# A change to a kernel

A Trainium2 kernel in Tile. Each change is traced through the code before it is run; then its result is given, and at the end why.

## The inputs

The reference program's inputs, by name, type and shape:

~~~text
x: float32 [64, 32, 256]
ctx_512: float32 [64, 257, 64]
L0_xattn_Wq: float32 [256, 256]
L0_xattn_Wkv_expand: float32 [512, 64]
L0_xattn_Wout: float32 [256, 256]
L0_attn_g_norm: float32 [256]
L0_attn_Wq: float32 [256, 2048]
L0_attn_Wkv: float32 [256, 256]
L0_attn_Wout: float32 [2048, 256]
L0_attn_g_out: float32 [256]
L0_ffn_Wr: float32 [16, 256]
L0_ffn_br: float32 [16]
L0_ffn_W1: float32 [1024, 256]
L0_ffn_W2: float32 [256, 1024]
L1_xattn_Wq: float32 [2048, 256]
L1_xattn_w_kc_q: float32 [16, 128, 192]
L1_xattn_w_kc_kv: float32 [16, 128, 64]
L1_xattn_W_qr: float32 [16, 192, 64]
L1_xattn_W_kr: float32 [16, 64, 64]
L1_xattn_Wo: float32 [256, 2048]
L1_attn_Wq: float32 [16, 256, 16]
L1_attn_bq: float32 [16, 16]
L1_attn_Wk: float32 [4, 256, 16]
L1_attn_bk: float32 [4, 16]
L1_attn_Wv: float32 [4, 256, 16]
L1_attn_bv: float32 [4, 16]
L1_ffn_router_w: float32 [256, 8]
L1_ffn_gate_w: float32 [8, 256, 512]
L1_ffn_up_w: float32 [8, 256, 512]
L1_ffn_down_w: float32 [8, 512, 256]
~~~

## The kernel

This version passes the check below. Parts that the changes do not touch are left out, as marked.

~~~python
from contextlib import ExitStack
import concourse.bass as bass
import concourse.tile as tile
from concourse import mybir
from concourse._compat import with_exitstack
F32 = mybir.dt.float32
AF = mybir.ActivationFunctionType
ALU = mybir.AluOpType
AX = mybir.AxisListType
PSUM = bass.MemoryType.PSUM
P = 128
B, S, D = 64, 32, 256
NT = B * S // P
NG = NT // 4
KC = D // P
NKV, DC = 257, 64
NH = 16
NE = 8
NS = NT + NE - 1
NR = NE * B * S + NE * P
DP = D + 4
FE = 3072
# ... lines 23 to 29 left out
def bc(ap, axis, n):
    shape = list(ap.shape)
    shape.insert(axis, n)
    return ap.unsqueeze(axis).to_broadcast(shape)
@with_exitstack
def perceiver_kernel(ctx: ExitStack, tc: tile.TileContext, a: dict, out: bass.AP):
    nc = tc.nc
    const = ctx.enter_context(tc.tile_pool(name="const", bufs=1))
    xtp = ctx.enter_context(tc.tile_pool(name="xtp", bufs=2))
    xnp = ctx.enter_context(tc.tile_pool(name="xnp", bufs=4))
    small = ctx.enter_context(tc.tile_pool(name="small", bufs=4))
    dram = ctx.enter_context(tc.tile_pool(name="dram", bufs=1, space=bass.MemoryType.DRAM))
    wc = ExitStack()
    wab = ExitStack()
    wd = ExitStack()
    wcp = wc.enter_context(tc.tile_pool(name="wcp", bufs=1, side="right"))
    wabp = wab.enter_context(tc.tile_pool(name="wabp", bufs=1, side="right"))
    wa = ExitStack()
    wap = wa.enter_context(tc.tile_pool(name="wap", bufs=1, side="right"))
    def weight(pool, name, shape):
        return pool.tile(shape, F32, name=name)
    def sm(name, shape):
        return small.tile(shape, F32, tag=name.split("_")[0], name=name)
    cst = const.tile([P, C_N], F32, name="cst")
    xf = [const.tile([P, DP], F32, tag=f"x{t}", name=f"x{t}") for t in range(NT)]
    xs = [x[:, :D] for x in xf]
    for t in range(4):
        nc.sync.dma_start(xs[t], a["x"][t * P : (t + 1) * P, :])
# ... lines 58 to 75 left out
        src_ = a["ctxa"].rearrange("d (t c) -> d t c", c=P)[:, 4 * g : 4 * g + 4, :]
        nc.sync.dma_start(ctxa[0:DC, 4 * g : 4 * g + 4, :], src_)
        nc.sync.dma_start(ctxa[DC:P, 4 * g : 4 * g + 4, 0:64], src_[:, :, 64:P])
    load_ctxa(0)
    a_o = weight(wap, "a_o", [P, KC, D])
# ... lines 81 to 90 stand in the diff
    m8 = cst[:, C_M8 : C_M8 + 8]
    m4 = cst[:, C_M4 : C_M4 + 4]
    caus = cst[:, C_CAUS : C_CAUS + S]
    desc = cst[:, C_DESC : C_DESC + 16]
    pad = const.tile([P, DP], F32, name="pad")
    def write_pad(n_):
        nc.vector.memset(pad, 0.0)
        nc.vector.memset(pad[:, D : D + 1], 2.0 * B * S)
        r0 = n_ * NE * P
        nc.sync.dma_start(
            srt[r0 : r0 + NE * P].rearrange("(j p) c -> p j c", p=P), bc(pad, 1, NE)
        )
    srt = dram.tile([NR, DP], F32, name="srt")
# ... lines 104 to 111 left out
    def rstd_of(mv, n, name, power=False):
        if power:
            rs = sm(f"lnr_{name}", [P, n])
            nc.gpsimd.tensor_scalar(rs, mv[:, :, 1], EPS, None, ALU.add)
            nc.gpsimd.tensor_tensor(rs, rs, mhalf[:, 0:n], ALU.pow)
            return rs
        ve = sm(f"lnv_{name}", [P, n])
        nc.vector.tensor_scalar_add(ve, mv[:, :, 1], EPS)
        sd = sm(f"lns_{name}", [P, n])
        nc.scalar.activation(sd, ve, AF.Sqrt)
        rs = sm(f"lnr_{name}", [P, n])
        nc.vector.reciprocal(rs, sd)
        return rs
    def stats(mv_slot, src, name):
        st = sm(f"lnb_{name}", [P, 6])
        nc.vector.bn_stats(st, src)
        nc.vector.bn_aggr(mv_slot, st)
    def ln_scale(mv, name, twice=False, power=False):
        rs = rstd_of(mv, 4, name, power)
        if twice:
            v2 = sm(f"lnw_{name}", [P, 4, 2])
            nc.vector.tensor_tensor(v2[:, :, 1], mv[:, :, 1], rs, ALU.mult)
            nc.vector.tensor_tensor(v2[:, :, 1], v2[:, :, 1], rs, ALU.mult)
            rs2 = rstd_of(v2, 4, f"{name}b", power)
            nc.vector.tensor_tensor(rs2, rs2, rs, ALU.mult)
            rs = rs2
        sh = sm(f"lnh_{name}", [P, 4])
        nc.vector.scalar_tensor_tensor(sh, mv[:, :, 0], -1.0, rs, ALU.mult, ALU.mult)
        return rs, sh
    def ln_out(x_, rs, sh, i, name, act=False):
        y = xnp.tile([P, D], F32, tag="xn", name=f"xn_{name}_{i}")
# ... lines 143 to 156 left out
    def ln_group(g, name, twice=False, act=False, power=False):
        mv = sm(f"lnm_{name}{g}", [P, 4, 2])
# ... lines 159 to 162 left out
    def norm(g, part, name, mvs, lat):
# ... lines 164 to 171 left out
        else:
            if part == 2:
                mv, rs = mvs[g]
# ... lines 175 to 180 left out
    def transposed(xn, ps, g, name, gain=None):
        xT = xtp.tile([P, KC, 512], F32, tag="xT", name=f"xT_{name}{g}")
        for k in range(KC):
            tp = ps.tile([P, 512], F32, tag="mm", name=f"tp_{name}{g}_{k}")
# ... lines 185 to 193 left out
    def transposed_part(xn, xT, ps, k, name):
        tp = ps.tile([P, 512], F32, tag="mm", name=f"tp_{name}_{k}")
# ... lines 196 to 212 left out
    def heads_on_partitions(s, ps, t, work, name):
        pt = ps.tile([P, 512], F32, tag="PT", name=f"ptp_{name}{t}")
        sf = s.rearrange("p h k -> p (h k)")
        for c in range(4):
            nc.tensor.transpose(pt[:, c * P : (c + 1) * P], sf[:, c * P : (c + 1) * P], ident)
        pT = work.tile([P, 4, P], F32, tag="pT", name=f"pT_{name}{t}")
        nc.scalar.copy(pT.rearrange("p c q -> p (c q)"), pt)
        return pT
# ... lines 221 to 251 left out
    mbp = mbw.enter_context(tc.tile_pool(name="mbp", bufs=8))
# ... lines 253 to 259 left out
        xT = latT[g]
# ... lines 261 to 264 left out
            kv_ps = ps.tile([P, D], F32, tag="mm", name=f"kvp{g}_{i}")
# ... lines 266 to 286 left out
        kT_ps = ps.tile([P, 512], F32, tag="mm", name=f"kTp{g}")
# ... lines 288 to 292 left out
    with tc.tile_pool(name="wA", bufs=2) as work, tc.tile_pool(
        name="psA", bufs=1, space=PSUM
    ) as ps1, tc.tile_pool(
        name="psA2", bufs=2, space=PSUM
    ) as ps2, tc.manual_schedule(engines={mybir.EngineType.PE}):
# ... lines 298 to 305 left out
        feats, sc, vals, turned, ctxo = {}, {}, {}, {}, {}
        def group(g, part):
# ... lines 308 to 313 left out
            if part == 0:
                feats[g][2] = transposed(lat.pop(g), ps2, g, "a")
            qT, kd, xT = feats[g]
            for o in range(KC):
                osl = slice(o * P, (o + 1) * P)
                if part == 1:
                    q_ps = ps2.tile([P, 512], F32, tag="mm", name=f"qa{g}_{o}")
# ... lines 321 to 324 left out
                    nc.scalar.copy(qT[:, o, :], q_ps)
                if part == 2:
                    k_ps = ps2.tile([P, 512], F32, tag="mm", name=f"ka{g}_{o}")
# ... lines 328 to 341 left out
        def score(t):
            g, i = divmod(t, 4)
            qT, kd, _ = feats[g]
            s_ps = ps1.tile([P, 4, 512], F32, tag="S", name=f"S_a{t}")
            scores(s_ps, qT, kd, i)
            sc[t] = softmax_rows(s_ps, t, work, "a")
        def power(t):
            nc.scalar.activation(sc[t], sc[t], AF.Exp)
        def share(t):
            s = sc[t]
            su = sm(f"su_a{t}", [P, NH])
            nc.vector.tensor_reduce(su, s, AX.X, ALU.add)
# ... lines 354 to 359 stand in the diff
            for jj in range(2):
                for z in range(2):
                    zs = slice(64 * z, 64 * z + 64)
                    for r in range(4):
                        nc.tensor.matmul(
                            v_ps[z][32 * r : 32 * r + 32, jj * D : (jj + 1) * D],
                            ctxa[zs, t, jj * S : (jj + 1) * S],
                            a_kv[zs, D : 2 * D],
                            start=True,
                            stop=True,
                            tile_position=(64 * z, 32 * r),
                        )
            for z in range(2):
                for jj in range(2):
                    nc.vector.tensor_tensor(
                        vd[:, 2 * z + jj],
                        v_ps[z][:, jj * D : (jj + 1) * D].rearrange(
                            "p (c h d) -> p c h d", c=4, h=4
                        ),
                        bc(bc(m4, 2, 16), 1, 4),
                        ALU.mult,
                    )
        def gather(t):
            pT, vd = turned.pop(t), vals.pop(t)
            o_ps = ps1.tile([P, KC, P], F32, tag="o", name=f"oa{t}")
            for j in range(4):
                for c in range(4):
                    p0 = 64 * (c % 2)
                    nc.tensor.matmul(
                        o_ps[p0 : p0 + 64, c // 2, j * S : (j + 1) * S],
                        vd[:, j, c].rearrange("p h d -> p (h d)"),
                        pT[:, c, j * S : (j + 1) * S],
# ... lines 392 to 395 left out
            nc.scalar.copy(oT, o_ps)
            if 2 <= t < 10:
                z, h4 = divmod(t - 2, 4)
# ... lines 399 to 409 left out
        def project(t):
            oT = ctxo.pop(t)
            y_ps = ps1.tile([P, D], F32, tag="o", name=f"ya{t}")
# ... lines 413 to 417 left out
        warm = ps2.tile([P, 256], F32, tag="mm", name="warm")
        zero = work.tile([P, 256], F32, tag="s", name="zero")
        nc.vector.memset(zero, 0.0)
        for _ in range(18):
# ... lines 422 to 461 left out
    def choose_turn(g, ps, work):
        xn = choice[g]
        xT = choice[g] = work.tile([P, KC, 512], F32, tag="xTr", name=f"xTr{g}", bufs=1)
        for k in range(KC):
            tp = ps.tile([P, 512], F32, tag="mm", name=f"tpr{g}_{k}")
# ... lines 467 to 472 left out
    def choose_blocks(g, ps, work):
        xT = choice[g]
        lg = work.tile([P, 4, 16], F32, tag="lg", name=f"lgc{g}", bufs=1)
        l_ps = ps.tile([P, 4, 16], F32, tag="mm", name=f"lpc{g}")
# ... lines 477 to 490 left out
        su = sm(f"suc_{g}", [P, 4])
# ... lines 492 to 516 left out
        mT_ps = ps.tile([16, 512], F32, tag="mm", name=f"mTp{g}")
# ... lines 518 to 540 left out
    def output(g, hs, i, ps, tag):
        y_ps = ps.tile([P, D], F32, tag=tag, name=f"yc{g}_{i}")
# ... lines 543 to 599 left out
    with tc.tile_pool(name="wB", bufs=2) as work, tc.tile_pool(
        name="psB", bufs=1, space=PSUM
    ) as ps1, tc.tile_pool(name="psB2", bufs=2, space=PSUM) as ps2, tc.manual_schedule(
        engines={
# ... lines 604 to 608 left out
    ):
# ... lines 610 to 640 left out
            q_ps = ps2.tile([P, 2, 256], F32, tag="mm", name=f"qb{pair}_{h2}")
# ... lines 642 to 662 left out
        def similar(t):
# ... lines 664 to 666 left out
            s_ps = ps1.tile([P, 512], F32, tag="S", name=f"Sb{t}")
# ... lines 668 to 688 left out
        def scale(t):
            s_ps, rq = sims[t]
            nc.vector.reciprocal(rq, rq)
            pT = sims[t] = work.tile([P, 512], F32, tag="pT", name=f"pTb{t}")
            nc.vector.tensor_tensor(pT, s_ps, rq, ALU.mult)
        def power(t):
            nc.scalar.activation(sims[t], sims[t], AF.Exp)
        def share(t):
            pT = sims[t]
# ... lines 698 to 702 left out
        def gather(t):
            g, i = divmod(t, 4)
            kv, pT = keys[g][1], sims.pop(t)
            oT = ctxo[t] = work.tile([P, NH, P], F32, tag="oT", name=f"oTb{t}", bufs=1)
            av = [ps1.tile([P, 512], F32, tag="W", name=f"avb{t}_{j}", bufs=4) for j in range(4)]
            for j in range(4):
                jsl = slice(j * S, (j + 1) * S)
                nc.tensor.matmul(av[j], kv[jsl, i, P:], pT[jsl, :], start=True, stop=True)
            for j in range(4):
                jsl = slice(j * S, (j + 1) * S)
                avr = av[j].rearrange("p (h q) -> p h q", h=NH)
                if j % 2 == 0:
                    nc.vector.tensor_copy(oT[:, :, jsl], avr)
                else:
                    nc.scalar.copy(oT[:, :, jsl], avr)
        def project(t):
            oT = ctxo.pop(t)
            y_ps = outs[t] = ps1.tile([P, D], F32, tag="y", name=f"yb{t}")
# ... lines 721 to 724 left out
        def norm_stats(t):
            mv = sm(f"lnm_bo{t}", [P, 1, 2])
# ... lines 727 to 732 left out
        def norm_out(t):
            y_ps, mv, sd = outs.pop(t)
# ... lines 735 to 746 left out
        AHEAD = 10
        fetch(0, work)
        keys_norm(1)
        for n_ in range(AHEAD):
# ... lines 751 to 783 left out
        def spread(g):
            mb = []
            for f in range(8):
                mb.append(mbp.tile([P, 512], F32, tag="mb", name=f"mb{g}_{f}"))
# ... lines 788 to 793 left out
        for f, (slot, place) in enumerate(
            ((13, 2), (13, 3), (14, 0), (14, 1), (14, 2), (14, 3), (15, 0), (15, 1))
        ):
            at(slot, place, lambda f=f: ff_hidden(f))
        for i, (slot, place) in enumerate(((15, 2), (15, 3), (16, 0), (16, 1))):
# ... lines 799 to 801 left out
        for t in range(NT + 1):
            parts = [AHEAD + 4 * t + z for z in range(4)]
# ... lines 804 to 849 left out
    w1 = wd1.enter_context(tc.tile_pool(name="wD1", bufs=1))
    with tc.tile_pool(name="wC", bufs=2) as work, tc.tile_pool(
        name="psC", bufs=2, space=PSUM
    ) as ps2, tc.manual_schedule(
        engines={mybir.EngineType.PE, mybir.EngineType.Activation}
    ):
# ... lines 856 to 975 left out
        xT = xT_c1
# ... lines 977 to 979 left out
        for g in range(1, NG):
            hs = []
            for f in range(8):
                hs.append(work.tile([P, 512], F32, tag="h", name=f"hc{g}_{f}", bufs=9))
                hidden(g, f, xT, mb[f], hs[f], ps2, "h")()
            if g == 1:
                mb = spread(2)
                xn = ln_group(2, "c", power=True)
# ... lines 988 to 990 left out
            if g == 3:
                xn = ln_group(0, "d", power=True)
# ... lines 993 to 998 left out
            for i in range(4):
                output(g, hs, i, ps2, "y")
                if (g, i) == (1, 1):
                    xT = transposed(xn, ps2, 2, "c")
# ... lines 1003 to 1007 left out
                if g == 3 and i == 0:
                    latT[0] = transposed(xn, ps2, 0, "d")
# ... lines 1010 to 1019 left out
    with mbw, wd1:
        wd.close()
        wc.close()
        wep = ctx.enter_context(tc.tile_pool(name="wep", bufs=1, side="right"))
        with tc.tile_pool(name="wD", bufs=2) as work, tc.tile_pool(
            name="psD", bufs=1, space=PSUM
# ... lines 1026 to 1032 stand in the diff
                e_w.tile([P, 4, 4, 4, NH + 1], F32, name=f"vde{z}", bufs=1) for z in range(3)
            ]
            def e_values():
                for vd_ in vd:
                    nc.gpsimd.memset(vd_, 0.0)
# ... lines 1038 to 1040 left out
            def e_bias(t):
                x4 = xs[t].rearrange("p (c h d) -> p c h d", c=4, h=4)
                bv = vec[:, V_BV : V_BV + DC].rearrange("p (c d) -> p c d", c=4)
                nc.gpsimd.tensor_tensor(x4, x4, bc(bv, 2, 4), ALU.add)
# ... lines 1045 to 1048 left out
                    xtp.tile([P, KC, 512], F32, tag="xT", name=f"xT_e{g}"),
                )
            def e_features(g, part, o, ps):
# ... lines 1052 to 1054 left out
                q_ps = ps.tile([P, 512], F32, tag="mm", name=f"qe{g}_{o}_{part}")
# ... lines 1056 to 1076 left out
            NB = B
# ... lines 1078 to 1121 left out
            def score(b):
                ct = rot[b // 4][0]
                qT = queries[b // 8]
                probs[b] = pb = work.tile([P, 2, 2, NKV], F32, tag="pp", name=f"pp{b}", bufs=3)
                for u in range(2):
                    s_ps = ps2.tile([P, 2, 512], F32, tag="S", name=f"Sd{b}_{u}")
                    for hh in range(2):
                        hs = slice(64 * hh, 64 * hh + 64)
# ... lines 1130 to 1138 left out
                    pp = pb[:, u]
# ... lines 1140 to 1158 left out
            def turn(b):
                pT = work.tile([P, 2, 512], F32, tag="pT", name=f"pTd{b}")
                for c in range(2):
                    pt = ps2.tile([P, 512], F32, tag="PT", name=f"pt{b}_{c}")
# ... lines 1163 to 1178 left out
            def gather(b):
                t, j = divmod(b, 4)
                if j == 0:
                    ctxo[t] = work.tile([P, 8, P], F32, tag="co", name=f"co{t}")
                na, (pT, o_ps) = rot[t][1], probsT.pop(b)
                for c in range(2):
                    for hh in range(2):
                        nc.tensor.matmul(
                            o_ps[64 * hh : 64 * hh + 64, 0, :],
                            na[:, j, c, :],
                            pT[:, c, hh * 256 : (hh + 1) * 256],
                            start=(c == 0),
                            stop=(c == 1),
                        )
                nc.vector.tensor_copy(
                    ctxo[t][:, :, j * S : (j + 1) * S],
                    o_ps[:, 0, :].rearrange("p (r q) -> p r q", r=8),
                )
            def project(t):
                co = ctxo.pop(t)
                y_ps = ps1.tile([P, D], F32, tag="mm", name=f"yd{t}")
# ... lines 1200 to 1221 left out
                        latT[g] = xtp.tile([P, KC, 512], F32, tag="xT", name=f"xT_d{g}")
# ... lines 1223 to 1237 left out
            for b in range(NB + 2):
# ... lines 1239 to 1260 left out
                if b == 16:
# ... lines 1262 to 1276 left out
                    for z, v0 in enumerate((V_BQ, V_BK)):
# ... lines 1278 to 1289 left out
    fwp = ctx.enter_context(tc.tile_pool(name="fwp", bufs=1))
    fw = fwp.tile([P, NE * FE], F32, name="fw")
    def load_expert(e, n_):
        key, k_ = (("f_wg", KC), ("f_wu", KC), ("f_wd", 4))[n_]
        c0 = e * FE + n_ * 1024
        nc.vector.memset(fw[:, c0 : c0 + 1], 0.0)
        nc.sync.dma_start(
            fw[:, c0 : c0 + 1024].rearrange("p (k i) -> p k i", k=k_),
            a[key][e].rearrange("(k p) i -> p k i", p=P),
        )
    w1 = ctx.enter_context(tc.tile_pool(name="wF1", bufs=1))
# ... lines 1301 to 1314 left out
    ntile = numbers("ntile", [[1, NS]], 0, NS)
    token = numbers("token", [[P, NT]], 1, NT)
    base = numbers("base", [[B * S, NE]], 0, NE)
    oh = w1.tile([P, NT, NE], F32, name="oh")
    cum = w1.tile([P, NT + 1, NE], F32, name="cum")
    nc.vector.memset(cum[:, 0, :], 0.0)
    done = w1.tile([P, NE], F32, name="done")
    nc.vector.memset(done, 0.0)
# ... lines 1323 to 1359 stand in the diff
        for i in range(n_):
            nc.tensor.transpose(
                tp[:, i * P : (i + 1) * P], xn[i][:, k * P : (k + 1) * P], ident
            )
        nc.scalar.copy(xT[:, k, :], tp)
    def route(ts, ps, tag):
        n_, t0 = len(ts), ts[0]
        xT = rows.pop(ts)[1]
        l_ps = ps.tile([P, n_, NE], F32, tag=tag, name=f"lpf{t0}")
        for i in range(n_):
            for k in range(KC):
                nc.tensor.matmul(
                    l_ps[:, i, :],
                    xT[:, k, i * P : (i + 1) * P],
                    f_r[:, k, :],
                    start=(k == 0),
                    stop=(k == KC - 1),
                )
        rt = sm(f"rtf_{t0}", [P, n_, NE])
        nc.scalar.activation(rt, l_ps, AF.Exp, scale=-1.0)
        nc.vector.tensor_scalar_add(rt, rt, 1.0)
        nc.vector.reciprocal(rt, rt)
        mx = sm(f"mxf_{t0}", [P, n_])
        nc.vector.tensor_reduce(mx, rt, AX.X, ALU.max)
        nc.vector.tensor_tensor(rt, rt, bc(mx, 2, NE), ALU.is_equal)
        nc.vector.tensor_tensor(rt, rt, bc(desc[:, 0:NE], 1, n_), ALU.mult)
        m2 = sm(f"m2f_{t0}", [P, n_])
        nc.vector.tensor_reduce(m2, rt, AX.X, ALU.max)
        nc.vector.tensor_tensor(oh[:, t0 : t0 + n_, :], rt, bc(m2, 2, NE), ALU.is_equal)
        for i, t in enumerate(ts):
            nc.vector.tensor_add(cum[:, t + 1, :], cum[:, t, :], oh[:, t, :])
            nc.gpsimd.tensor_copy(xf[t][:, D + 1 : D + 2], mx[:, i : i + 1])
    def places(ts, ps, tag):
        n_ = len(ts)
        gs = slice(ts[0], ts[0] + n_)
        rank = ps.tile([P, n_ * NE], F32, tag=tag, name=f"rank{ts[0]}")
        nc.tensor.matmul(
            rank, tri, oh[:, gs, :].rearrange("p t e -> p (t e)"), start=True, stop=False
        )
        nc.tensor.matmul(
            rank, one, cum[:, gs, :].rearrange("p t e -> p (t e)"), start=False, stop=True
        )
        sl = sm(f"slr_{ts[0]}", [P, n_, NE])
        nc.vector.tensor_tensor(
            sl, rank.rearrange("p (t e) -> p t e", e=NE), bc(base, 1, n_), ALU.add
        )
        nc.vector.tensor_tensor(sl, sl, oh[:, gs, :], ALU.mult)
        slf = sm(f"slf_{ts[0]}", [P, n_])
        nc.vector.tensor_reduce(slf, sl, AX.X, ALU.add)
        for i, t in enumerate(ts):
            place[t] = slf[:, i : i + 1]
    def send(t):
        nc.vector.tensor_copy(slots[:, t : t + 1], place.pop(t))
        d = nc.gpsimd.indirect_dma_start(
            out=srt,
            out_offset=bass.IndirectOffsetOnAxis(ap=slots[:, t : t + 1], axis=0),
            in_=xf[t],
            in_offset=None,
        ).ins
# ... lines 1419 to 1426 stand in the diff
        n_t = w1.tile([P, NE, NT], F32, tag="n_t", name=f"n_t{n_tok}")
        nc.vector.tensor_tensor(
            n_t, bc(cnt, 2, NT), bc(n128 if last else n128e, 1, NE), ALU.is_gt
# ... lines 1430 to 1436 stand in the diff
        L = NE - 1
        te = w1.tile([P, n, L], F32, tag="te", name=f"te{n_tok}")
        nc.vector.tensor_tensor(
            te, bc(ntile[:, 0:n], 2, L), bc(upto[:, 0:L], 1, n), ALU.is_ge
        )
        tef = w1.tile([P, n], F32, tag="tef", name=f"tef{n_tok}")
        nc.vector.tensor_reduce(tef, te, AX.X, ALU.add)
        tei = w1.tile([P, n], I32, name=f"tei{n_tok}")
        nc.vector.tensor_scalar_mul(tef, tef, float(FE))
# ... lines 1446 to 1459 stand in the diff
        rowi = w1.tile([P, n], I32, name=f"rowi{n_tok}")
        nc.vector.tensor_copy(rowi, row)
        if not last:
            nc.vector.tensor_scalar(upto, upto, float(n), 0.0, ALU.subtract, ALU.max)
            nc.vector.tensor_sub(left, left, upto)
            nc.vector.tensor_scalar_max(left, left, 0.0)
            nc.vector.tensor_add(done, done, left)
# ... lines 1467 to 1479 stand in the diff
            if g >= NG or part == 3:
                return []
            if part == 0:
                e_group_start(g)
# ... lines 1484 to 1487 left out
            return [lambda o=o: e_features(g, part, o, ps2) for o in range(KC)]
        def bias(g, part):
            for i in range(2 * part, 2 * part + 2):
                e_bias(4 * g + i)
# ... lines 1492 to 1498 stand in the diff
            nc.scalar.activation(sc[t], sc[t], AF.Exp)
        def values(t):
            g, i = divmod(t, 4)
            v_ps = ps1.tile([P, 4, DC], F32, tag="v", name=f"ve{t}")
            for j in range(4):
                for k in range(KC):
                    for r in range(4):
                        nc.tensor.matmul(
                            v_ps[32 * r : 32 * r + 32, j, :],
                            feats[g][2][:, k, i * P + j * S : i * P + (j + 1) * S],
                            e_v[:, k, :],
                            start=(k == 0),
                            stop=(k == KC - 1),
                        )
            return v_ps
        def place_values(t, v_ps):
            for r in range(4):
                rs = slice(32 * r, 32 * r + 32)
                dst = vd[t % 3][rs].rearrange("p j c h d -> p (j c) h d")[:, :, r, :NH]
                src = v_ps[rs].rearrange("p j (c d) -> p (j c) d", c=4)
                if r == 0:
                    nc.vector.tensor_copy(dst, src)
                else:
                    nc.scalar.copy(dst, src)
        def gather(t):
            pT = turned.pop(t)
            o_ps = ps1.tile([P, NH, NH + 1], F32, tag="o", name=f"oe{t}")
            for c in range(4):
                for j in range(4):
                    nc.tensor.matmul(
                        o_ps[j * S : (j + 1) * S, 4 * c : 4 * c + 4, :],
                        pT[:, c, j * S : (j + 1) * S],
                        vd[t % 3][:, j, c].rearrange("p h d -> p (h d)"),
                        start=True,
                        stop=True,
                    )
            ri = sm(f"ri_e{t}", [P, NH])
            nc.vector.reciprocal(ri, o_ps[:, :, NH])
            on = work.tile([P, D], F32, tag="on", name=f"one{t}", bufs=1)
            nc.vector.tensor_tensor(
# ... lines 1539 to 1558 stand in the diff
        power(0)
# ... lines 1560 to 1750 stand in the diff
    c[:, C_ID : C_ID + P] = np.eye(P)
    c[:, C_BLK : C_BLK + P] = (p[:, None] // S) == (p[None, :] // S)
    c[:, C_M8 : C_M8 + 8] = (p[:, None] // 16) == np.arange(8)
    c[:, C_M4 : C_M4 + 4] = (p[:, None] // S) == np.arange(4)
# ... lines 1755 to 1757 left out
    inv = f(1.0) / np.power(f(10000.0), np.arange(0, DC, 2, dtype=f) / f(DC), dtype=f)
    fr = np.arange(NKV, dtype=f)[:, None] * inv[None, :]
    sin = np.repeat(np.sin(fr), 2, axis=-1)
    cos = np.repeat(np.cos(fr), 2, axis=-1)
# ... lines 1762 to 1773 left out
def kernel(**inputs):
# ... lines 1775 to 1778 left out
    ctx = i["ctx_512"]
# ... lines 1780 to 1787 left out
    vecs[:, V_BK : V_BK + KC] = np.repeat(i["L1_attn_bk"], 4, axis=0).reshape(KC, P).T
    ctxn = np.zeros((B, NKV + 1, DC), dt)
    ctxn[:, :NKV] = ctx
    arrays = {
# ... lines 1792 to 1794 left out
        "x": i["x"].reshape(B * S, D),
        "ctxa": ctx[:, :S, :].transpose(2, 0, 1).reshape(DC, B * S),
        "ctxT": ctx[:, _key_order(np), :].transpose(2, 0, 1),
# ... lines 1798 to 1831 left out
~~~

## The check

Each version is built for the chip and then run in the instruction-level simulator with its race detector on. The run must end, and the outputs must be finite and agree with the reference within bounds. A version can fail by a data race, a semaphore race, a deadlock, NaN or inf, wrong values, a read of memory that it has not written, or a refusal by the build. The simulator fills memory that was never written with NaN and refuses most reads of bytes that still belong to an earlier tile. Tile gives a tile its slot at its first write; tiles of one tag take their slots in the order in which the code first writes them, while other ready work may be reordered; a deadlock over slots is found when the kernel is built.

## Change 1, to the kernel above

~~~diff
--- before.py
+++ after.py
@@ -81,10 +81,14 @@
     nc.sync.dma_start(a_o, a["a_woT"].rearrange("(k p) o -> p k o", p=P))
     vec = const.tile([P, V_N], F32, name="vec")
     nc.sync.dma_start(vec, a["vecs"])
-    for t in range(4, NT):
+    for t in range(4, 8):
         nc.sync.dma_start(xs[t], a["x"][t * P : (t + 1) * P, :])
     for g in range(1, NG):
         load_ctxa(g)
+    def load_x(g, sign):
+        for t in range(4 * g, 4 * g + 4):
+            nc.gpsimd.tensor_copy(xs[t][:, 0:1], sign[:, 0:1])
+            nc.sync.dma_start(xs[t], a["x"][t * P : (t + 1) * P, :])
     nc.sync.dma_start(cst[:, C_COST:], a["consts"][:, C_COST:])
     ident = cst[:, C_ID : C_ID + P]
     blk = cst[:, C_BLK : C_BLK + P]
@@ -354,6 +358,8 @@
             ri = sm(f"ri_a{t}", [P, NH])
             nc.vector.reciprocal(ri, su)
             nc.gpsimd.tensor_tensor(s, s, bc(ri, 2, S), ALU.mult)
+            if t < 2:
+                load_x(2 + t, su)
         def values(t):
             vd = vals[t] = work.tile([P, 4, 4, 4, NH], F32, tag="vd", name=f"vda{t}", bufs=3)
             v_ps = [ps2.tile([P, 512], F32, tag="mm", name=f"va{t}_{z}") for z in range(2)]
@@ -1026,7 +1032,7 @@
         ) as ps1, tc.tile_pool(
             name="psD2", bufs=2, space=PSUM
         ) as ps2, tc.manual_schedule(engines={mybir.EngineType.PE}):
-            we0 = ExitStack()
+            we0 = ctx.enter_context(ExitStack())
             e_w = we0.enter_context(tc.tile_pool(name="wE0", bufs=2, side="right"))
             feats = {}
             vd = [
@@ -1323,37 +1329,41 @@
     slots = w1.tile([P, NT], mybir.dt.uint32, name="slots")
     for t in range(NT):
         nc.gpsimd.tensor_copy(xf[t][:, D : D + 1], token[:, t : t + 1])
+    ROUTED = ((0, 1, 2, 3),) + tuple((t, t + 1) for t in range(4, NT, 2))
     rows = {}
     sent = []
     loads = []
     place = {}
     def route_stats(t):
-        g, i = divmod(t, 4)
-        if i == 0:
-            rows[g] = sm(f"lnf_{g}", [P, 4, 2])
-        stats(rows[g][:, i, :], xs[t], f"f{t}")
-    def route_norm(ts):
-        g, i0 = divmod(ts[0], 4)
+        ts = next(ts for ts in ROUTED if t in ts)
+        if t == ts[0]:
+            rows[ts] = sm(f"lnf_{t}", [P, 4, 2])
+        stats(rows[ts][:, t - ts[0], :], xs[t], f"f{t}")
+        if t == ts[-1]:
+            route_scale(ts)
+    def route_scale(ts):
         n_ = len(ts)
-        mv = rows[g][:, i0 : i0 + n_, :]
-        sc2 = sm(f"lnq_f{ts[0]}", [P, 4, 2])
+        mv = rows[ts][:, 0:n_, :]
+        sc2 = rows[ts] = sm(f"lnq_f{ts[0]}", [P, 4, 2])
         rs = rstd_of(mv, n_, f"f{ts[0]}", True)
         nc.gpsimd.tensor_copy(sc2[:, :n_, 0], rs)
         nc.gpsimd.tensor_tensor(rs, rs, mv[:, :, 0], ALU.mult)
         nc.gpsimd.tensor_scalar(sc2[:, :n_, 1], rs, -1.0, None, ALU.mult)
-        rows[ts] = []
+        for i, t in enumerate(ts):
+            nc.gpsimd.tensor_copy(xf[t][:, D + 2 : DP], sc2[:, i, :])
+    def route_norm(ts):
+        sc2, rows[ts] = rows[ts], []
         for i, t in enumerate(ts):
             y = xnp.tile([P, D], F32, tag="xn", name=f"xn_f{t}")
             nc.scalar.activation(
                 y, xs[t], AF.Identity, scale=sc2[:, i, 0:1], bias=sc2[:, i, 1:2]
             )
             rows[ts].append(y)
-            nc.gpsimd.tensor_copy(xf[t][:, D + 2 : DP], sc2[:, i, :])
     def route_turn(ts, k, work, ps, tag):
         n_ = len(ts)
         if k == 0:
             rows[ts] = rows[ts], work.tile(
-                [P, KC, n_ * P], F32, tag=f"xTf{n_}", name=f"xTf{ts[0]}", bufs=1
+                [P, KC, n_ * P], F32, tag="xTf", name=f"xTf{ts[0]}", bufs=1
             )
         xn, xT = rows[ts]
         tp = ps.tile([P, n_ * P], F32, tag=tag, name=f"tpf{ts[0]}_{k}")
@@ -1419,8 +1429,11 @@
         for e in sent + loads:
             tc.declare_no_dep(d, e.name, reason="rows of different tokens")
         sent.append(d)
-    def give_out(n_tok, n, ps, tag):
-        last = n_tok == NT
+    EARLY = (10, 12, 14, NT)
+    FIRST = [0] + [(P * n_ - NE * (P - 1) + P - 1) // P for n_ in EARLY[:3]] + [NS]
+    def give_out(n_tok, ps, tag):
+        last, z = n_tok == NT, EARLY.index(n_tok)
+        n = FIRST[z + 1] - FIRST[z]
         cnt = ps.tile([P, NE], F32, tag=tag, name=f"cnt{n_tok}")
         nc.tensor.matmul(cnt, one, cum[:, n_tok, :], start=True, stop=True)
         yield
@@ -1430,7 +1443,7 @@
         )
         left = w1.tile([P, NE], F32, tag="left", name=f"left{n_tok}")
         nc.vector.tensor_reduce(left, n_t, AX.X, ALU.add)
-        if n_tok > 12:
+        if n_tok > EARLY[0]:
             nc.vector.tensor_sub(left, left, done)
         upto = w1.tile([P, NE], F32, tag="upto", name=f"upto{n_tok}")
         nc.vector.tensor_tensor_scan(upto, one[:, 0:NE], left, 0.0, ALU.mult, ALU.add)
@@ -1446,14 +1459,14 @@
         nc.vector.tensor_copy(tei, tef)
         step = w1.tile([P, L], F32, tag="step", name=f"step{n_tok}")
         nc.vector.tensor_scalar(step, left[:, 0:L], -1.0, float(NT), ALU.mult, ALU.add)
-        if n_tok > 12:
+        if n_tok > EARLY[0]:
             nc.vector.tensor_sub(step, step, done[:, 0:L])
             nc.vector.tensor_add(step, step, done[:, 1:NE])
         nc.vector.tensor_tensor(te, te, bc(step, 1, n), ALU.mult)
         row = w1.tile([P, n], F32, tag="row", name=f"row{n_tok}")
         nc.vector.tensor_reduce(row, te, AX.X, ALU.add)
         nc.vector.tensor_add(row, row, ntile[:, 0:n])
-        if n_tok > 12:
+        if n_tok > EARLY[0]:
             nc.vector.tensor_scalar(row, row, done[:, 0:1], float(P), ALU.add, ALU.mult)
         else:
             nc.vector.tensor_scalar_mul(row, row, float(P))
@@ -1467,13 +1480,16 @@
         yield rowi, tei
     with tc.tile_pool(name="wE", bufs=2) as work, tc.tile_pool(
         name="psE", bufs=1, space=PSUM
-    ) as ps1, tc.tile_pool(name="psE2", bufs=1, space=PSUM) as ps2, tc.manual_schedule(
+    ) as ps1, tc.manual_schedule(
         engines={
             mybir.EngineType.PE,
             mybir.EngineType.DVE,
             mybir.EngineType.Activation,
         }
     ):
+        ps2 = ps1
+        s_banks = ExitStack()
+        ps_s = s_banks.enter_context(tc.tile_pool(name="psES", bufs=1, space=PSUM))
         sc, turned, mvs = {}, {}, {}
         lat[1] = lat["e1"]
         def group(g, part):
@@ -1492,7 +1508,7 @@
         def score(t):
             g, i = divmod(t, 4)
             qT, kd, xT = feats[g]
-            s_ps = ps1.tile([P, 4, 512], F32, tag="S", name=f"S_e{t}")
+            s_ps = ps_s.tile([P, 4, 512], F32, tag="S", name=f"S_e{t}")
             scores(s_ps, qT, kd, i)
             sc[t] = softmax_rows(s_ps, t, work, "e")
         def power(t):
@@ -1539,20 +1555,54 @@
                 on.rearrange("p (h d) -> p h d", h=NH), o_ps[:, :, :NH], bc(ri, 2, 16), ALU.mult
             )
             nc.gpsimd.tensor_tensor(xs[t], xs[t], on, ALU.add)
-        most, rest = (12, 13, 14), (15,)
+        R = ROUTED
+        steps_n = {6: R[0], 8: R[1], 10: R[2], 11: R[3], 13: R[4]}
+        steps_r = {7: R[0], 9: R[1], 11: R[2], 12: R[3], 14: R[4]}
+        sends = {
+            7: (0,), 8: (1,), 9: (2, 3), 10: (4, 5), 11: (6,), 12: (7, 8), 13: (9,), 14: (10, 11)
+        }
         def router_parts(t):
-            g, z = divmod(t - 5, 4)
-            ts = tuple(range(4 * g, 4 * g + 4))
             fns = []
-            if 0 <= g < 3:
-                if z == 0:
-                    fns += [lambda k=k: route_turn(ts, k, work, ps2, "mm") for k in range(KC)]
-                if z == 1:
-                    fns.append(lambda: route(ts, ps2, "mm"))
-                if z == (1 if g == 2 else 2):
-                    fns.append(lambda: places(ts, ps2, "mm"))
+            if t in steps_r:
+                fns.append(lambda: route(steps_r[t], ps2, "mm"))
+            if t in steps_n:
+                fns += [lambda k=k: route_turn(steps_n[t], k, work, ps2, "mm") for k in range(KC)]
+            if t in steps_r:
+                fns.append(lambda: places(steps_r[t], ps2, "mm"))
             return fns
-        sends = {8: (0,), 9: (1,), 10: (2,), 11: (3,), 12: (4, 5), 13: (6, 7), 14: (8, 9, 10, 11)}
+        landed = mybir.DependencyInfo(mybir.DependencyClass.Sync, mybir.DependencyReason.DATA)
+        rows_of, made = {}, {}
+        def level(j):
+            return sum(j >= f for f in FIRST[1:4])
+        def load_rows(j):
+            z = level(j)
+            rowi = table[z][0]
+            r = work.tile([P, DP], F32, tag="r", name=f"r{j}", bufs=7)
+            row = nc.sync.value_load(
+                rowi[0:1, j - FIRST[z] : j - FIRST[z] + 1], min_val=0, max_val=NR - P
+            )
+            ld = nc.sync.dma_start(r, srt[bass.ds(row, P), :]).ins
+            for d in sent:
+                tc.add_manual_dep(ld, d.name, landed, reason="rows of any token")
+            loads.append(ld)
+            rows_of[j] = [r]
+        def rows_norm(j):
+            r = rows_of[j][0]
+            xn = work.tile([P, D], F32, tag="xn", name=f"xns{j}")
+            nc.vector.tensor_scalar(
+                xn, r[:, :D], r[:, D + 2 : D + 3], r[:, D + 3 : D + 4], ALU.mult, ALU.add
+            )
+            ti = work.tile([P, 1], mybir.dt.uint32, tag="ti", name=f"ti{j}", bufs=4)
+            nc.vector.tensor_copy(ti, r[:, D : D + 1])
+            rows_of[j] += [ti, xn]
+        def rows_turn(j):
+            xn = rows_of[j].pop()
+            tp = ps1.tile([P, KC, P], F32, tag=next(banks["a"]), name=f"tps{j}")
+            for k in range(KC):
+                nc.tensor.transpose(tp[:, k, :], xn[:, k * P : (k + 1) * P], ident)
+            xT = work.tile([P, KC, P], F32, tag="xTs", name=f"xTs{j}")
+            nc.scalar.copy(xT, tp)
+            rows_of[j].append(xT)
         v_ps = {}
         score(0)
         v_ps[0] = values(0)
@@ -1560,191 +1610,169 @@
         for fn in group(1, 0) + group(1, 1):
             fn()
         place_values(0, v_ps.pop(0))
-        for t in range(NT + 1):
+        for t in range(NT - 1):
             parts = group(t // 4 + 1, t % 4) if t > 1 else []
+            n_own = len(parts)
             parts += router_parts(t)
-            if t == NT - 1:
-                given = give_out(12, 5, ps2, "mm")
-                parts.append(lambda: next(given))
-            if t + 1 < NT:
-                score(t + 1)
+            if t == EARLY[0] + 3:
+                given = give_out(EARLY[0], ps2, "mm")
+                parts.insert(0, lambda: next(given))
+            score(t + 1)
             for fn in parts[:1]:
                 fn()
             if t > 0:
                 gather(t - 1)
+            if n_own < 2 and t in steps_n:
+                route_norm(steps_n[t])
             for fn in parts[1:2]:
                 fn()
-            if t + 1 < NT:
-                v_ps[t + 1] = values(t + 1)
+            if n_own > 1 and t in steps_n:
+                route_norm(steps_n[t])
+            v_ps[t + 1] = values(t + 1)
             for fn in parts[2:3]:
                 fn()
-            if t + 1 < NT:
-                power(t + 1)
-            if t < NT:
-                turned[t] = heads_on_partitions(sc.pop(t), ps1, t, work, "e")
+            power(t + 1)
+            turned[t] = heads_on_partitions(sc.pop(t), ps1, t, work, "e")
             for fn in parts[3:]:
                 fn()
-            if t + 1 < NT:
-                place_values(t + 1, v_ps.pop(t + 1))
-            if t == NT - 1:
+            place_values(t + 1, v_ps.pop(t + 1))
+            if t == EARLY[0] + 3:
                 table = {0: next(given)}
-            if t >= NT - 1:
-                route_stats(t - 1)
-                route_norm(most if t < NT else rest)
             for n_ in range(2 * t, 2 * t + 2):
                 if n_ < 3 * NE:
                     load_expert(n_ // 3, n_ % 3)
             norm(t // 4 + 2, t % 4, "e", mvs, lat)
             if t % 4 in (0, 3) and 0 < (t + 1) // 4 < NG - 1:
                 bias((t + 1) // 4 + 1, t % 4 == 0)
-            if 0 < t < NT - 1:
+            if 0 < t:
                 route_stats(t - 1)
-                if t % 4 == 0:
-                    route_norm(tuple(range(t - 4, t)))
             for t_ in sends.get(t, ()):
                 send(t_)
-    we0.close()
-    with tc.tile_pool(name="wF", bufs=2) as work:
-        landed = mybir.DependencyInfo(mybir.DependencyClass.Sync, mybir.DependencyReason.DATA)
-        with tc.tile_pool(name="psF", bufs=2, space=PSUM) as ps2, tc.manual_schedule(
-            engines={
-                mybir.EngineType.PE,
-                mybir.EngineType.DVE,
-                mybir.EngineType.Activation,
-            }
-        ):
-            def load_rows(j):
-                z = 0 if j < 5 else 5 if j < 8 else 8
-                rowi = table[z][0]
-                r = work.tile([P, DP], F32, tag="r", name=f"r{j}", bufs=8)
-                row = nc.sync.value_load(
-                    rowi[0:1, j - z : j - z + 1], min_val=0, max_val=NR - P
-                )
-                ld = nc.sync.dma_start(r, srt[bass.ds(row, P), :]).ins
-                for d in sent:
-                    tc.add_manual_dep(ld, d.name, landed, reason="rows of any token")
-                loads.append(ld)
-                rows_of[j] = [r]
-            def rows_norm(j):
-                r = rows_of[j][0]
-                xn = work.tile([P, D], F32, tag="xn", name=f"xns{j}")
-                nc.vector.tensor_scalar(
-                    xn, r[:, :D], r[:, D + 2 : D + 3], r[:, D + 3 : D + 4], ALU.mult, ALU.add
-                )
-                ti = work.tile([P, 1], mybir.dt.uint32, tag="ti", name=f"ti{j}", bufs=4)
-                nc.vector.tensor_copy(ti, r[:, D : D + 1])
-                rows_of[j] += [ti, xn]
-            def rows_turn(j):
-                xn = rows_of[j].pop()
-                tp = ps2.tile([P, KC, P], F32, tag="tp", name=f"tps{j}")
+            if t == EARLY[0] + 3:
+                for j in range(FIRST[1]):
+                    load_rows(j)
+        s_banks.close()
+        ps_gu = s_banks.enter_context(tc.tile_pool(name="psF", bufs=2, space=PSUM))
+        banks = {"a": iter(("v", "PT") * 99), "b": iter(("mm", "o") * 99)}
+        def gate_up(j, z, xT, off):
+            pp = ps_gu.tile([P, 512], F32, tag="gu"[z], name=f"{'gu'[z]}s{j}")
+            for k in range(KC):
+                nc.tensor.matmul(
+                    pp,
+                    xT[:, k, :],
+                    fw[:, bass.ds(off + (z * 1024 + k * 512), 512)],
+                    start=(k == 0),
+                    stop=(k == KC - 1),
+                )
+            return pp
+        def turn_hidden(j, h):
+            tp = ps1.tile([P, 4, P], F32, tag=next(banks["a"]), name=f"tph{j}")
+            for c in range(4):
+                nc.tensor.transpose(tp[:, c, :], h[:, c * P : (c + 1) * P], ident)
+            hT = work.tile([P, 4, P], F32, tag="pT", name=f"hTs{j}")
+            nc.vector.tensor_copy(hT, tp)
+            return hT
+        def down(j, r, ti, off, hT):
+            y_ps = ps1.tile([P, D], F32, tag=next(banks["b"]), name=f"ys{j}")
+            for c in range(4):
+                nc.tensor.matmul(
+                    y_ps,
+                    hT[:, c, :],
+                    fw[:, bass.ds(off + (2048 + c * D), D)],
+                    start=(c == 0),
+                    stop=(c == 3),
+                )
+            o = work.tile([P, D], F32, tag="o", name=f"os{j}", bufs=3)
+            nc.vector.scalar_tensor_tensor(
+                o, y_ps, r[:, D + 1 : D + 2], r[:, :D], ALU.mult, ALU.add
+            )
+            nc.gpsimd.indirect_dma_start(
+                out=out,
+                out_offset=bass.IndirectOffsetOnAxis(ap=ti, axis=0),
+                in_=o,
+                in_offset=None,
+                bounds_check=B * S - 1,
+                oob_is_err=False,
+            )
+        p12, p14 = ROUTED[-2], ROUTED[-1]
+        def mm():
+            return ps1, next(banks["b"])
+        def give(n_tok):
+            given = give_out(n_tok, *mm())
+            next(given)
+            table[EARLY.index(n_tok)] = next(given)
+        def loads_to(j):
+            for j_ in range(len(rows_of) + len(gone), min(j, NS)):
+                load_rows(j_)
+        def norms_to(j):
+            for j_ in range(len(normed), min(j, NS)):
+                normed.append(j_)
+                rows_norm(j_)
+        gone, normed = [], []
+        norms_to(1)
+        turned[NT - 1] = heads_on_partitions(sc.pop(NT - 1), ps1, NT - 1, work, "e")
+        gather(NT - 2)
+        route_norm(p12)
+        rows_turn(0)
+        for j in range(NS + 1):
+            if j < NS:
+                z = level(j)
+                off = nc.tensor.value_load(
+                    table[z][1][0:1, j - FIRST[z] : j - FIRST[z] + 1],
+                    min_val=0,
+                    max_val=(NE - 1) * FE,
+                )
+                g_ps = gate_up(j, 0, rows_of[j][2], off)
+            if j == 0:
+                give(EARLY[1])
+                loads_to(FIRST[2])
+                gather(NT - 1)
+                route_stats(NT - 2)
                 for k in range(KC):
-                    nc.tensor.transpose(tp[:, k, :], xn[:, k * P : (k + 1) * P], ident)
-                xT = work.tile([P, KC, P], F32, tag="xTs", name=f"xTs{j}")
-                nc.scalar.copy(xT, tp)
-                rows_of[j].append(xT)
-            def gate_up(j, z, xT, off):
-                pp = ps2.tile([P, 512], F32, tag="gu"[z], name=f"{'gu'[z]}s{j}")
+                    route_turn(p12, k, work, *mm())
+            if j == 1:
+                places(p12, *mm())
+                for t in p12:
+                    send(t)
+            if j == 3:
+                places(p14, *mm())
+                for t in p14:
+                    send(t)
+            if j > 0:
+                made[j - 1][1] = turn_hidden(j - 1, made[j - 1][1])
+            if j < NS:
+                u_ps = gate_up(j, 1, rows_of[j][2], off)
+                if j == 0:
+                    route(p12, *mm())
+                h = work.tile([P, 512], F32, tag="s", name=f"hs{j}")
+                nc.scalar.activation(h, g_ps, AF.Silu)
+                nc.vector.tensor_tensor(h, h, u_ps, ALU.mult)
+                made[j] = [off, h]
+            if j == 0:
+                route_stats(NT - 1)
+            if j == 1:
                 for k in range(KC):
-                    nc.tensor.matmul(
-                        pp,
-                        xT[:, k, :],
-                        fw[:, bass.ds(off + (z * 1024 + k * 512), 512)],
-                        start=(k == 0),
-                        stop=(k == KC - 1),
-                    )
-                return pp
-            def turn_hidden(j, h):
-                tp = ps2.tile([P, 4, P], F32, tag="tp", name=f"tph{j}")
-                for c in range(4):
-                    nc.tensor.transpose(tp[:, c, :], h[:, c * P : (c + 1) * P], ident)
-                hT = work.tile([P, 4, P], F32, tag="hT", name=f"hTs{j}")
-                nc.vector.tensor_copy(hT, tp)
-                return hT
-            def down(j, r, ti, off, hT):
-                y_ps = ps2.tile([P, D], F32, tag="y", name=f"ys{j}")
-                for c in range(4):
-                    nc.tensor.matmul(
-                        y_ps,
-                        hT[:, c, :],
-                        fw[:, bass.ds(off + (2048 + c * D), D)],
-                        start=(c == 0),
-                        stop=(c == 3),
-                    )
-                o = work.tile([P, D], F32, tag="o", name=f"os{j}", bufs=3)
-                nc.vector.scalar_tensor_tensor(
-                    o, y_ps, r[:, D + 1 : D + 2], r[:, :D], ALU.mult, ALU.add
-                )
-                nc.gpsimd.indirect_dma_start(
-                    out=out,
-                    out_offset=bass.IndirectOffsetOnAxis(ap=ti, axis=0),
-                    in_=o,
-                    in_offset=None,
-                    bounds_check=B * S - 1,
-                    oob_is_err=False,
-                )
-            rows_of = {}
-            made = {}
-            for j in range(5):
-                load_rows(j)
-            for k in range(KC):
-                route_turn(most, k, work, ps2, "y")
-            for j in range(2):
-                rows_norm(j)
-            rows_turn(0)
-            def router(n_):
-                if n_ == 0:
-                    route(most, ps2, "y")
-                elif n_ == 1:
-                    for k in range(KC):
-                        route_turn(rest, k, work, ps2, "y")
-                elif n_ == 2:
-                    places(most, ps2, "y")
-                    for t in most:
-                        send(t)
-                elif n_ == 3:
-                    given = give_out(15, 3, ps2, "y")
-                    next(given)
-                    table[5] = next(given)
-                    for j in range(5, 8):
-                        load_rows(j)
-                elif n_ == 4:
-                    route(rest, ps2, "y")
-                elif n_ == 5:
-                    places(rest, ps2, "y")
-                    send(rest[0])
-                elif n_ == 6:
-                    given = give_out(NT, NS - 8, ps2, "y")
-                    next(given)
-                    table[8] = next(given)
-            for j in range(NS + 1):
-                if j < NS:
-                    z = 0 if j < 5 else 5 if j < 8 else 8
-                    off = nc.tensor.value_load(
-                        table[z][1][0:1, j - z : j - z + 1], min_val=0, max_val=(NE - 1) * FE
-                    )
-                    g_ps = gate_up(j, 0, rows_of[j][2], off)
-                if j == 0:
-                    router(0)
-                if j > 0:
-                    made[j - 1][1] = turn_hidden(j - 1, made[j - 1][1])
-                if j < NS:
-                    u_ps = gate_up(j, 1, rows_of[j][2], off)
-                    h = work.tile([P, 512], F32, tag="h", name=f"hs{j}")
-                    nc.scalar.activation(h, g_ps, AF.Silu)
-                    nc.vector.tensor_tensor(h, h, u_ps, ALU.mult)
-                    made[j] = [off, h]
-                router(2 * j + 1)
-                if j + 1 < NS:
-                    rows_turn(j + 1)
-                if j > 0:
-                    r, ti, _ = rows_of.pop(j - 1)
-                    down(j - 1, r, ti, *made.pop(j - 1))
-                if j < 3:
-                    router(2 * j + 2)
-                if 3 <= j and j + 5 < NS:
-                    load_rows(j + 5)
-                if j + 2 < NS:
-                    rows_norm(j + 2)
+                    route_turn(p14, k, work, *mm())
+                give(EARLY[2])
+                loads_to(FIRST[3])
+            if j < 2:
+                norms_to(j + 2)
+            if j + 1 < NS:
+                rows_turn(j + 1)
+            if j == 0:
+                route_norm(p14)
+            if j == 2:
+                route(p14, *mm())
+            if j > 0:
+                r, ti, _ = rows_of.pop(j - 1)
+                gone.append(j - 1)
+                down(j - 1, r, ti, *made.pop(j - 1))
+            if j == 3:
+                give(NT)
+            if j >= 3:
+                loads_to(j + 5)
+            norms_to(j + 3)
+        s_banks.close()
 def _constants(np):
     c = np.zeros((P, C_N), np.float32)
     p = np.arange(P)
~~~

### Trace

1. Hunks in the diff's order.
 - Loads: `x` tiles 8..15 move into `load_x`, a GpSimd write of column 0 followed by a DMA.
 - `share(t)` calls `load_x(2 + t, su)` for t = 0, 1.
 - `we0` is entered into `ctx`, so pool `wE0` lives to the end.
 - Routing: `ROUTED` is one group of 4 and six pairs. `rows` is keyed by tuple, `route_scale` is split out of `route_norm`, and tag `xTf` is merged.
 - `give_out` takes its range from `EARLY` and `FIRST`.
 - PSUM: `ps2 = ps1`. `S` moves to pool `psES`, closed later and replaced by `psF` (tags `g`, `u`, bufs=2).
 - Router timetable: `steps_n`, `steps_r`, `sends`.
 - Expert helpers now use `work` of `wE` and tags `v`, `PT`, `mm`, `o`.
 - The main loop stops at t = 14, with `give_out(10)` at t = 13. The tail is rewritten around the expert loop.

2. `load_x`: who writes `xs[8..15]` before they are read? `nc.gpsimd.tensor_copy(xs[t][:, 0:1], sign[:, 0:1])` is followed in code by a whole-row DMA, a tracked write after write, and `su` is written by the `tensor_reduce` above it. Group 2's first reader in the first phase is in lines 422 to 461, left out, so its order against `share(0)` is not shown. Nothing printed shows a fault.

3. PSUM banks. In `psE`, `v` and `PT` are at most 2 KiB, `o` is 16·17·4 = 1088 B, and `mm` is at most 2 KiB. That is one bank each, and bufs=1 gives 4. `S` is [P,4,512], another 4. The sum is 8, the number of banks the Trainium skill's PSUM page gives. After `s_banks.close()`, `psF` holds `g` and `u` twice, 4 banks, so the total is 8 again.

4. SBUF: `wE` gains `r` 7·1040, `xn` and `xTs` 2048 each, `o` 3072 and small `ti` tiles, about 14 KiB. The sizes of many tiles in `wE0`, `const` and `small` are in left-out lines, so the total cannot be formed.

5. `FIRST`: for n = 10, (1280 − 1016 + 127)//128 = 391//128 = 3. For 12, 647//128 = 5. For 14, 903//128 = 7. NS = 16 + 8 − 1 = 23, so `FIRST` = [0, 3, 5, 7, 23], and the widths are 3, 2, 2 and 16. `level(j)` gives 0 for j < 3, 1 for 3 and 4, 2 for 5 and 6, then 3. The indices `j - FIRST[z]` stay in range.

6. Routing order. `route_stats(t-1)` at trip t completes (0..3) at t = 4, (4,5) at 6, (6,7) at 8, (8,9) at 10 and (10,11) at 12. The norms come at 6, 8, 10, 11 and 13, each later. `places` runs at 7, 9, 11, 12 and 14. The sends at 7 (0), 10 (4,5), 11 (6), 12 (7,8) and 14 (10,11) all follow their `places`. `cum[:, 10, :]`, used by `give_out(10)` at t = 13, is complete after `route` of (8,9) at t = 12. These reads have their writers.

7. Tag `xTf`, bufs=1, at t = 11, where two groups meet. `parts` is [route (6,7), turn 0 of (8,9), turn 1, places]. `route` reads the old `xTf` before turn 0's copy writes the new one, so the slot can pass on.

8. Tag `mm`, now one bank in `psE`, at t = 13. `group(4, 1)` returns [] because `g >= NG`, so `n_own` = 0. `steps_r` has no 13, and `steps_n[13]` = (10,11) adds two `route_turn` calls. Then `parts.insert(0, lambda: next(given))` gives `parts` = [give, turn 0, turn 1].

 The trip in code order:
 - `score(14)`
 - give: `cnt = ps.tile([P, NE], F32, tag=tag, ...)` with tag `mm`, its matmul, then `yield`
 - `gather(12)`, then `route_norm((10, 11))`
 - turn 0: `tp = ps.tile([P, n_ * P], F32, tag=tag, ...)`, tag `mm`, transposes
 - `values(14)`, then turn 1 (another `mm` tile), `power(14)`, `heads_on_partitions`
 - `place_values(14, ...)`
 - `table = {0: next(given)}`

 The read of `cnt` is `nc.vector.tensor_tensor(n_t, bc(cnt, 2, NT), ...)`. It stands directly after the `yield`, so it is issued only at the last entry of the list. Can turn 0's tile take the `mm` slot before that read?

9. The slot has one buffer. `cnt` was first written by its matmul and is released only after its last accessor, the Vector read. Turn 0's first transpose therefore waits for that read. The phase is under `manual_schedule` with PE, DVE and Activation, so these three queues keep the code's order. The Vector read must first let `place_values(14)` pass, whose r == 0 branch is `nc.vector.tensor_copy(dst, src)` from `v_ps`. That `v_ps` is written by `values(14)` on TensorE, which stands after turn 0 in the TensorE order.

 The circle:
 - turn 0 (TensorE) waits for the release of `cnt`
 - the release waits for `n_t` (Vector)
 - `n_t` comes after `place_values(14)` on Vector
 - `place_values(14)` waits for `values(14)` on TensorE
 - `values(14)` comes after turn 0 on TensorE

 No edge depends on timing or data.

10. Could another slot or escape break the circle? `route_turn` passes no `bufs`, and the call is `route_turn(steps_n[t], k, work, ps2, "mm")` with `ps2 = ps1`, the pool opened with `bufs=1`. `give_out(EARLY[0], ps2, "mm")` uses the same pool and tag. Both are one slot. In the version before, the give part ran at t = 15, where `group` and `router_parts(15)` (g = 2, z = 2) add no part, so no `mm` tile came between `cnt` and its read. The new trip at t = 13 puts two there. The circle stands.

11. Does the tail repeat this? `give(n_tok)` calls `next(given)` twice in succession, so `cnt` is read before another tile of its tag is written. `turn_hidden` and `rows_turn` alternate `v` and `PT`, each read by a copy in the same call. `down` and the router steps alternate `mm` and `o`, also read in the same call. In the tail `heads_on_partitions` uses `PT` before `rows_turn(0)` takes `v`. These close.

12. `rows_of` in `loads_to`: `len(rows_of) + len(gone)` counts 3 after `load_rows` of 0..2, then 5, 7 and onward. With 7 buffers of `r`, `loads_to(8)` at j = 3 comes after `down(2)` in the same trip has freed rows 0..2, so five tiles (3..7) are live. This closes.

13. Weighing. The left-out order in step 2 and the unformed space total in step 4 are open but show no fault. The circle over the single `mm` slot at t = 13 is certain on every schedule that keeps the three queues in code order, and slot deadlocks are found when the kernel is built. The forecast is that the build reports a deadlock between the `mm` tile of `route_turn` for tiles 10 and 11 and the unread `cnt10`.

Verdict before the run: it deadlocks (chance of passing: 4 in 100).

### Result

The version deadlocked.

~~~text
DeadlockException: Deadlock detected!
Tile tpf10_0_11345 (needed by I-11346, InstMatmult from kernel.py::1371) is waiting for a slot of tag 'mm' of pool 'psE' (bufs=1); all of that tag's slots are held by cnt10_11316.
If the tiles on a line above must be live at the same time, raise bufs= for their tag or give some of them another tag.
  line 1856, in kernel: with tile.TileContext(nc) as tc:
~~~

## Why change 1 failed

Another version passed the same check. Against the failing version (the hunks that bear on the fault; 4 others are left out):

~~~diff
--- before.py
+++ after.py
@@ -1436,7 +1436,6 @@
         n = FIRST[z + 1] - FIRST[z]
         cnt = ps.tile([P, NE], F32, tag=tag, name=f"cnt{n_tok}")
         nc.tensor.matmul(cnt, one, cum[:, n_tok, :], start=True, stop=True)
-        yield
         n_t = w1.tile([P, NE, NT], F32, tag="n_t", name=f"n_t{n_tok}")
         nc.vector.tensor_tensor(
             n_t, bc(cnt, 2, NT), bc(n128 if last else n128e, 1, NE), ALU.is_gt
@@ -1477,7 +1476,7 @@
             nc.vector.tensor_sub(left, left, upto)
             nc.vector.tensor_scalar_max(left, left, 0.0)
             nc.vector.tensor_add(done, done, left)
-        yield rowi, tei
+        return rowi, tei
     with tc.tile_pool(name="wE", bufs=2) as work, tc.tile_pool(
         name="psE", bufs=1, space=PSUM
     ) as ps1, tc.manual_schedule(
@@ -1563,6 +1562,8 @@
         }
         def router_parts(t):
             fns = []
+            if t == 13:
+                fns.append(lambda: None)
             if t in steps_r:
                 fns.append(lambda: route(steps_r[t], ps2, "mm"))
             if t in steps_n:
@@ -1572,6 +1573,9 @@
             return fns
         landed = mybir.DependencyInfo(mybir.DependencyClass.Sync, mybir.DependencyReason.DATA)
         rows_of, made = {}, {}
+        table = {}
+        def give(n_tok, ps, tag):
+            table[EARLY.index(n_tok)] = give_out(n_tok, ps, tag)
         def level(j):
             return sum(j >= f for f in FIRST[1:4])
         def load_rows(j):
@@ -1615,8 +1619,7 @@
             n_own = len(parts)
             parts += router_parts(t)
             if t == EARLY[0] + 3:
-                given = give_out(EARLY[0], ps2, "mm")
-                parts.insert(0, lambda: next(given))
+                parts.append(lambda: give(EARLY[0], ps2, "mm"))
             score(t + 1)
             for fn in parts[:1]:
                 fn()
@@ -1636,8 +1639,6 @@
             for fn in parts[3:]:
                 fn()
             place_values(t + 1, v_ps.pop(t + 1))
-            if t == EARLY[0] + 3:
-                table = {0: next(given)}
             for n_ in range(2 * t, 2 * t + 2):
                 if n_ < 3 * NE:
                     load_expert(n_ // 3, n_ % 3)
~~~

`give_out` is a generator. Its matmul writes `cnt`, then comes `yield`, and the only read of `cnt`, the `n_t` `tensor_tensor`, runs at the second `next(given)`.

At t = 13 `group(4, 1)` returns [], so `parts.insert(0, ...)` makes `parts` [give, turn 0, turn 1]. Turn 0 is `route_turn((10, 11), 0, ...)`, asking for tag `mm` of `psE`, bufs=1. `cnt10` holds that slot until `n_t`.

DVE reaches `n_t` only after `place_values(14)`, whose r == 0 copy reads `v_ps` from `values(14)`. TensorE issues `values(14)` after turn 0's transposes. With both engines in the `manual_schedule` list, the circle has no exit, and `tpf10_0` waits on `cnt10`, as printed.

The deciding rule comes from the message and the code: a one-slot tag needs its holder's last read ordered before work that depends on the next tile.

The repair drops `yield`, returns the table directly, and appends `give` so that it runs in `parts[3:]`, after both turns and before `place_values(14)`. Thus `cnt` is written and read in one call. The `lambda: None` keeps turn 0 behind `route_norm`. This cures the cycle. In the original kernel the give ran at t = 15, where no `mm` tile came between matmul and read.

On a chip. The build stops while the instructions are being ordered, so no program exists and nothing reaches a chip.

The trace in hindsight. Steps 8 and 9 decided it: they list trip 13 and close the circle from turn 0 through `cnt` and `place_values(14)` back to `values(14)`. The message names the same pair, `tpf10_0` and `cnt10`, in the same tag and pool with bufs=1. Recounted: `FIRST` is [0, 3, 5, 7, 23], the banks sum to 8 both before and after `s_banks.close()`, and the live `r` tiles at j = 3 are five. Step 2 rested on left-out lines and step 4 on a total that could not be formed. The failing run does not settle step 2; the other version passed the check, but 4 of its hunks are left out, so the print does not show that it keeps that part unchanged. No second fault was named.

To carry over. When a split routine that holds a PSUM tile across a `yield` is moved to another loop trip, list every tile of the same tag first written between its write and its read, and check with the in-order queues whether that read sits behind work depending on those tiles.
